# State-space layer, feed-forward block and multi-head attention with conditioned normalisation

A Trainium2 kernel in Tile, and a series of changes to it. Each change is traced through the code, then its result is given.

The first loop walks `order`, the batch and 512-row chunk pairs, and interleaves the state-space scan, the feed-forward matmuls and the attention projections, writing queries and keys (both as high and low halves) and values to DRAM tiles. The second loop counts steps `j`, eight to each block of batch, head pair and query chunk: `keep` and `across` form scores and their maximum 15 steps ahead, `exponentials` runs on ScalarE, and `weighted` multiplies by the values one step later. Finished rows are divided by their sums, projected, added to the residual and normalised by calls placed in the `due` lists, each of which runs in the order in which it was filled. Pools with a fixed number of slots hold every SBUF and PSUM tile, Tile derives the semaphores from the accesses, and `ctx.enter_context(tc.manual_schedule())` keeps the written order.

## The inputs

The reference program's inputs, by name, type and shape:

~~~text
x: float32 [2, 2048, 512]
cond_1024: float32 [2, 512]
L0_cond_Wm: float32 [512, 3072]
L0_cond_bm: float32 [3072]
L0_cond_Lam_re: float32 [128]
L0_cond_Lam_im: float32 [128]
L0_cond_B_re: float32 [128, 512]
L0_cond_B_im: float32 [128, 512]
L0_cond_C_re: float32 [512, 128]
L0_cond_C_im: float32 [512, 128]
L0_cond_D_diag: float32 [512]
L0_cond_log_step: float32 [128]
L0_cond_Wc: float32 [512, 1024]
L0_cond_bc: float32 [1024]
L0_cond_W1: float32 [512, 2048]
L0_cond_b1: float32 [2048]
L0_cond_W2: float32 [2048, 512]
L0_cond_b2: float32 [512]
L1_cond_ln_g: float32 [512]
L1_cond_ln_b: float32 [512]
L1_cond_Wg: float32 [512, 512]
L1_cond_bg: float32 [512]
L1_cond_Wb: float32 [512, 512]
L1_cond_bb: float32 [512]
L1_cond_Wqkv: float32 [1536, 512]
L1_cond_bqkv: float32 [1536]
L1_cond_Wp: float32 [512, 512]
L1_cond_bp: float32 [512]
L1_cond_W1: float32 [2048, 512]
L1_cond_b1: float32 [2048]
L1_cond_W2: float32 [512, 2048]
L1_cond_b2: float32 [512]
~~~

## The kernel

This version passes the check below. Parts that the changes do not touch are left out, as marked.

~~~python
from contextlib import ExitStack
import concourse.bass as bass
import concourse.tile as tile
from concourse import mybir
from concourse.masks import make_identity
from concourse._compat import with_exitstack
F32 = mybir.dt.float32
HALF = mybir.dt.float32r
I32 = mybir.dt.int32
AF = mybir.ActivationFunctionType
ALU = mybir.AluOpType
AX = mybir.AxisListType
PSUM = bass.MemoryType.PSUM
DRAM = bass.MemoryType.DRAM
P = 128
EPS = 1e-5
ROUND = 12582912.0
LOG2E = 1.4426950408889634
LN2_HI = 0.693359375
LN2_LO = -2.12194440e-4
TWO_OVER_PI = 0.6366197723675814
PIO2_1 = 1.5703125
PIO2_2 = 4.837512969970703125e-4
PIO2_3 = 7.54978995489188216e-8
N_MOD = 10
SHIFT_A, SCALE_A, GATE_A, SHIFT_F, SCALE_F, GATE_F, SCALE_C, SHIFT_C, GAMMA, BETA = range(N_MOD)
V_D, V_B1, V_B2, V_LNG, V_LNB, V_BQ, V_BK, V_BV, V_BP = 40, 44, 60, 64, 68, 72, 76, 80, 84
V_LRE, V_LIM, V_STEP = 88, 89, 90
N_VECS = 91
# ... lines 30 to 51 left out
):
    nc = tc.nc
    NB, L, D = x.shape
    KC = D // P
    CH = 512
    TT = CH // P
    NCH = L // CH
    FC = w1.shape[1] // P
    NH, HD = 16, 32
    NG = D // P
    NKT = L // P
    NQ = L // CH
    const = ctx.enter_context(tc.tile_pool(name="const", bufs=1))
    small = ctx.enter_context(tc.tile_pool(name="small", bufs=2))
    dpool = ctx.enter_context(tc.tile_pool(name="dpool", bufs=1, space=DRAM))
    vec = const.tile([P, N_VECS], F32, name="vec")
    nc.sync.dma_start(vec, vecs)
    cond = const.tile([P, KC, NB], F32, name="cond")
    nc.sync.dma_start(cond, condT.rearrange("(k p) b -> p k b", p=P))
    ident = const.tile([P, P], F32, name="ident")
    make_identity(nc, ident)
    cond_q = const.tile([P, KC, 32], F32, name="cond_q")
    nc.gpsimd.memset(cond_q, 0.0)
    nc.gpsimd.tensor_copy(cond_q[:, :, :NB], cond)
    four = const.tile([P, NB], F32, name="four")
    mod = const.tile([P, N_MOD, KC, NB], F32, name="mod")
    u_scale = const.tile([P, KC, NB], F32, name="u_scale")
    z_scale = const.tile([P, KC, NB], F32, name="z_scale")
    z_shift = const.tile([P, KC, NB], F32, name="z_shift")
    gate_b2 = const.tile([P, KC, NB], F32, name="gate_b2")
    r_scale = const.tile([P, KC, NB], F32, name="r_scale")
    r_shift = const.tile([P, KC, NB], F32, name="r_shift")
    s_scale = const.tile([P, KC, NB], F32, name="s_scale")
    s_shift = const.tile([P, KC, NB], F32, name="s_shift")
    x2 = [dpool.tile([L, D], F32, name=f"x2_{b}") for b in range(NB)]
    kd = [dpool.tile([2, D, L], F32, name=f"kd_{b}") for b in range(NB)]
    qd = [dpool.tile([2, D, L], F32, name=f"qd_{b}") for b in range(NB)]
    vd = [dpool.tile([L, D], F32, name=f"vd_{b}") for b in range(NB)]
    od = [dpool.tile([D, L], F32, name=f"od_{b}") for b in range(NB)]
    sd = [dpool.tile([NH, L], F32, name=f"sd_{b}") for b in range(NB)]
    invd = [dpool.tile([NH, L], F32, name=f"invd_{b}") for b in range(NB)]
    def per_feature(at):
        return vec[:, at : at + KC].unsqueeze(2).to_broadcast([P, KC, NB])
    def rsqrt(v, y, n):
        nc.vector.tensor_scalar(
            y.bitcast(I32), v.bitcast(I32), -0.5, float(0x5F3759DF), ALU.mult, ALU.add
        )
        for _ in range(3):
            a = small.tile([P, n], F32, name="rs_a", tag=f"rs_a{n}")
            nc.vector.tensor_mul(a, y, y)
            b = small.tile([P, n], F32, name="rs_b", tag=f"rs_b{n}")
            nc.vector.tensor_mul(b, a, v)
            c = small.tile([P, n], F32, name="rs_c", tag=f"rs_c{n}")
            nc.vector.tensor_scalar(c, b, -0.5, 1.5, ALU.mult, ALU.add)
            nc.vector.tensor_mul(y, y, c)
    def ln_stats(src, n, mean, rstd):
        mv = small.tile([P, n, 2], F32, name="ln_mv", tag=f"ln_mv{n}")
        for t in range(n):
            st = small.tile([P, 6], F32, name="ln_st", tag="ln_st", bufs=4)
            nc.vector.bn_stats(st, src[:, t, :])
            nc.vector.bn_aggr(mv[:, t, :], st)
        v = small.tile([P, n], F32, name="ln_v", tag=f"ln_v{n}")
        nc.vector.tensor_scalar(v, mv[:, :, 1], EPS, None, ALU.add)
        nc.vector.tensor_copy(mean, mv[:, :, 0])
        rsqrt(v, rstd, n)
    def normalise(dst, src, mean, rstd, t):
        nc.vector.tensor_scalar(
            dst, src, mean[:, t : t + 1], rstd[:, t : t + 1], ALU.subtract, ALU.mult
        )
    def to_features(dst, xn, scale, shift, b, k, psum, tag):
        pt = psum.tile([P, CH], F32, name="pt_tf", tag=tag)
        for t in range(TT):
            nc.tensor.transpose(pt[:, t * P : (t + 1) * P], xn[:, t, k * P : (k + 1) * P], ident)
        nc.scalar.activation(
            dst[:, k, :], pt, AF.Identity,
            bias=shift[:, k, b : b + 1], scale=scale[:, k, b : b + 1],
        )
    def halves(hi, lo, psum, bias):
        nc.scalar.activation(hi, psum, AF.Identity, bias=bias, scale=1.0)
        nc.vector.scalar_tensor_tensor(lo, psum, bias, hi.bitcast(F32), ALU.add, ALU.subtract)
    def along_rows(dst, cols, psum, tag):
        pt = psum.tile([P, CH], F32, name="pt_ar", tag=tag)
        for k in range(KC):
            nc.tensor.matmul(
                pt[:, k * P : (k + 1) * P], cols[k].to_broadcast([P, P]), ident,
                start=True, stop=True,
            )
        nc.scalar.copy(dst, pt)
    ctx.enter_context(tc.manual_schedule())
    early, late = ExitStack(), ExitStack()
    xnp = late.enter_context(tc.tile_pool(name="xnp", bufs=1))
    xlate = late.enter_context(tc.tile_pool(name="xlate", bufs=1))
    wlate = late.enter_context(tc.tile_pool(name="wlate", bufs=1))
    work1 = late.enter_context(tc.tile_pool(name="work", bufs=2))
    banks = [late.enter_context(tc.tile_pool(name="ps_a", bufs=1, space=PSUM))]
    banks.append(early.enter_context(tc.tile_pool(name="ps_b", bufs=1, space=PSUM)))
    ps1 = early.enter_context(tc.tile_pool(name="ps", bufs=2, space=PSUM, side="right"))
    xpool = early.enter_context(tc.tile_pool(name="xpool", bufs=1, side="right"))
    wts = early.enter_context(tc.tile_pool(name="wts", bufs=1, side="right"))
    s5c = early.enter_context(tc.tile_pool(name="s5c", bufs=1, side="right"))
    gates = early.enter_context(tc.tile_pool(name="gates", bufs=1, side="right"))
    feat = early.enter_context(tc.tile_pool(name="feat", bufs=1, side="right"))
    s5w = early.enter_context(tc.tile_pool(name="s5w", bufs=1, side="right"))
    class Banks:
        def tile(self, shape, dtype, name, tag=None):
            banks.append(banks.pop(0))
            return banks[-1].tile(shape, dtype, name=name, tag="ps")
# ... lines 159 to 162 left out
    def load_x(b, c):
        i = index[b, c] % 3
        xt[b, c] = (xlate if i == 1 else xpool).tile([P, TT, D], F32, name=f"x_{b}_{c}", tag=f"x{i}")
        nc.sync.dma_start(
            xt[b, c], x[b, c * CH : (c + 1) * CH, :].rearrange("(t p) d -> p t d", p=P)
        )
    sources = [(w_mod, 512 * i) for i in range(6)] + [(w_c, 0), (w_c, 512), (w_gT, 0), (w_bT, 0)]
    wms = {}
    def load_mod(m, pool, tag):
        src, at = sources[m]
        wms[m] = pool.tile([P, KC, D], F32, name=f"wm{m}", tag=tag)
        nc.sync.dma_start(wms[m], src[:, at : at + D].rearrange("(k p) f -> p k f", p=P))
    def modulate(pm, *ms, first=0):
        for i, m in enumerate(ms, first):
            w = wms.pop(m)
            pq = ps1.tile([P, D], F32, name="pq", tag="ph")
# ... lines 179 to 182 left out
            quarters = work1.tile([P, D], F32, name="quarters", tag="hid", bufs=3)
# ... lines 184 to 187 left out
    def modulated(pm, *ms):
        for i, m in enumerate(ms):
            at = slice(i * KC * NB, (i + 1) * KC * NB)
            nc.vector.tensor_tensor(
                mod[:, m], pm[:, at].rearrange("p (k b) -> p k b", b=NB), per_feature(4 * m), ALU.add
            )
# ... lines 194 to 196 left out
    br = s5w.tile([P, D], F32, name="br", tag="m2")
    bi = s5w.tile([P, D], F32, name="bi", tag="m3")
    c2_re = s5c.tile([P, D], F32, name="c2_re")
    c2_im = s5c.tile([P, D], F32, name="c2_im")
# ... lines 201 to 208 left out
    w1_sb = wts.tile([P, KC, FC * P], F32, name="w1_sb")
    w2_sb = wts.tile([P, FC, D], F32, name="w2_sb")
# ... lines 211 to 215 left out
    def col(name):
        return s5c.tile([P, 1], F32, name=name)
    def ts(dst, a, s1, s2, op0, op1=None):
        if op1 is None:
            nc.vector.tensor_scalar(dst, a, s1, None, op0)
        else:
            nc.vector.tensor_scalar(dst, a, s1, s2, op0, op1)
    def stt(dst, a, s, b, op0, op1):
        nc.vector.scalar_tensor_tensor(dst, a, s, b, op0, op1)
    def poly(dst, r, cs):
        ts(dst, r, cs[-1], None, ALU.mult)
        for c in reversed(cs[1:-1]):
            stt(dst, dst, c, r, ALU.add, ALU.mult)
        ts(dst, dst, cs[0], None, ALU.add)
    def exp_full(dst, a, n):
        q, k, r = col(f"{n}q"), col(f"{n}k"), col(f"{n}r")
        ts(q, a, 88.0, -87.0, ALU.min, ALU.max)
        ts(k, q, LOG2E, ROUND, ALU.mult, ALU.add)
        ts(k, k, ROUND, None, ALU.subtract)
        stt(r, k, -LN2_HI, q, ALU.mult, ALU.add)
        stt(r, k, -LN2_LO, r, ALU.mult, ALU.add)
        poly(dst, r, [1.0, 1.0, 1 / 2, 1 / 6, 1 / 24, 1 / 120, 1 / 720, 1 / 5040])
        e = s5c.tile([P, 1], I32, name=f"{n}e")
        ts(e, k, 127.0, 8388608.0, ALU.add, ALU.mult)
        nc.vector.tensor_mul(dst, dst, e.bitcast(F32))
# ... lines 241 to 267 left out
    t_re = s5c.tile([P, CH], F32, name="t_re")
    t_im = s5c.tile([P, CH], F32, name="t_im")
# ... lines 270 to 278 left out
    def phases():
        n = 1
        ta = s5w.tile([P, CH], F32, name="ta", tag="m0")
        tb = s5w.tile([P, CH], F32, name="tb", tag="m1")
        while n < CH:
            neg = s5c.tile([P, 1], F32, name="neg")
# ... lines 285 to 306 left out
    bT_re = s5c.tile([P, KC, P], F32, name="bT_re")
    bT_im = s5c.tile([P, KC, P], F32, name="bT_im")
    bb_re = s5w.tile([P, D], F32, name="bb_re", tag="m4")
    bb_im = s5w.tile([P, D], F32, name="bb_im", tag="m5")
# ... lines 311 to 317 left out
    def gate_row(b, name, cols):
        g = gates.tile([P, D], F32, name=f"{name}_{b}", tag=name)
        along_rows(g, [cols[:, k, b : b + 1] for k in range(KC)], ones, None)
        gate[b, name] = g
    def normalised(b, c):
        xc = xt[b, c]
        mean = small.tile([P, TT], F32, name="mean")
        rstd = small.tile([P, TT], F32, name="rstd")
        ln_stats(xc, TT, mean, rstd)
        xn = xnp.tile([P, TT, D], F32, name="xn")
        for t in range(TT):
            normalise(xn[:, t, :], xc[:, t, :], mean, rstd, t)
        xns[b, c] = xn
    def features(b, c, k, scale, shift, tag):
        if k == 0:
            fts[b, c] = (wlate if tag == "hT" else feat).tile([P, KC, CH], F32, name="fT", tag=tag)
        to_features(fts[b, c], xns[b, c], scale, shift, b, k, ones, None)
    def tag_of(b, c):
        return f"f{index[b, c] % 2}"
    def s5_features(b, c, k):
        features(b, c, k, u_scale, mod[:, SHIFT_A], tag_of(b, c))
    def s5_in(b, c):
        uT = fts.pop((b, c))
        bu = []
        for w in (bT_re, bT_im):
            pu = ones.tile([P, CH], F32, name="pu")
            for k in range(KC):
                nc.tensor.matmul(pu, w[:, k, :], uT[:, k, :], start=k == 0, stop=k == KC - 1)
            bu.append(pu)
        bus[b, c] = bu
    def s5_turn(b, c):
        bu = bus.pop((b, c))
        m = [s5w.tile([P, CH], F32, name=f"m{i}") for i in range(6)]
        nc.vector.tensor_mul(m[0], bu[0], t_re)
        nc.vector.tensor_mul(m[3], bu[0], t_im)
        nc.vector.tensor_mul(m[1], bu[1], t_im)
        nc.vector.tensor_mul(m[2], bu[1], t_re)
        nc.vector.tensor_add(m[0], m[0], m[1])
        nc.gpsimd.tensor_tensor(m[2], m[2], m[3], ALU.subtract)
        bus[b, c] = m
    def s5_scan(b, c):
# ... lines 359 to 370 left out
        for i, h in enumerate((h_re, h_im)):
            keep = small.tile([P, 1], F32, name=f"last{i}")
# ... lines 373 to 375 left out
    def s5_direct(b, c, tiles=range(TT)):
        xc, xn = xt[b, c], xns[b, c]
        for t in tiles:
            nc.gpsimd.tensor_tensor(xn[:, t, :], xn[:, t, :], gate[b, "r_scale"], ALU.mult)
            nc.gpsimd.tensor_tensor(xc[:, t, :], xc[:, t, :], gate[b, "r_shift"], ALU.add)
            nc.gpsimd.tensor_tensor(xc[:, t, :], xc[:, t, :], xn[:, t, :], ALU.add)
    def s5_out(b, c, t):
        xc = xt[b, c]
        h_re, h_im = hs[b, c]
        cols = slice(t * P, (t + 1) * P)
        pa = ones.tile([P, CH], F32, name="pa")
        nc.tensor.matmul(pa, h_re[:, cols], c2_re, start=True, stop=False)
        nc.tensor.matmul(pa, h_im[:, cols], c2_im, start=False, stop=True)
        g = work1.tile([P, D], F32, name="gated")
        nc.vector.tensor_mul(g, pa, gate[b, "gate_a"])
        nc.gpsimd.tensor_tensor(xc[:, t, :], xc[:, t, :], g, ALU.add)
    def ff_norm(b, c):
        normalised(b, c)
        for t in range(TT):
            nc.gpsimd.tensor_tensor(xt[b, c][:, t, :], xt[b, c][:, t, :], gate[b, "gb2"], ALU.add)
    def ff_features(b, c, k):
        features(b, c, k, z_scale, z_shift, tag_of(b, c))
    def ff_first(b, c, f):
        ph = ps1.tile([P, CH], F32, name="ph")
        for k in range(KC):
            nc.tensor.matmul(
                ph, w1_sb[:, k, f * P : (f + 1) * P], fts[b, c][:, k, :], start=k == 0, stop=k == KC - 1
            )
        hids[f] = work1.tile([P, CH], F32, name="hid", bufs=3)
        nc.scalar.activation(
            hids[f], ph, AF.Gelu_apprx_tanh, bias=vec[:, V_B1 + f : V_B1 + f + 1], scale=1.0
        )
    def ff_second(b, c, f):
        if f == 0:
            pos[b, c] = ps1.tile([P, TT, D], F32, name="po", bufs=1)
        hid = hids.pop(f)
        for t in range(TT):
            nc.tensor.matmul(
                pos[b, c][:, t, :], hid[:, t * P : (t + 1) * P], w2_sb[:, f, :],
                start=f == 0, stop=f == FC - 1,
            )
    def ff_out(b, c):
        xc, po = xt[b, c], pos.pop((b, c))
        for t in range(TT):
            g = work1.tile([P, D], F32, name="gated")
            nc.vector.tensor_mul(g, po[:, t, :], gate[b, "gate_f"])
            nc.gpsimd.tensor_tensor(xc[:, t, :], xc[:, t, :], g, ALU.add)
    def at_norm(b, c):
        normalised(b, c)
        xc = xt.pop((b, c))
        for t in range(TT):
            nc.gpsimd.tensor_tensor(xc[:, t, :], xc[:, t, :], bp_row, ALU.add)
        nc.sync.dma_start(x2[b][c * CH : (c + 1) * CH, :].rearrange("(t p) d -> p t d", p=P), xc)
    def at_features(b, c, k):
        features(b, c, k, s_scale, s_shift, "hT")
    def at_heads(b, c, i):
        w, bias, dst = ((wk, V_BK, kd[b]), (wq, V_BQ, qd[b]))[i // KC]
        g, hT = i % KC, fts[b, c]
        at = slice(c * CH, (c + 1) * CH)
        pk = ones.tile([P, CH], F32, name="pk")
# ... lines 436 to 439 left out
        hi = work1.tile([P, CH], HALF, name="hi")
        lo = work1.tile([P, CH], HALF, name="lo", bufs=1)
        halves(hi, lo, pk, vec[:, bias + g : bias + g + 1])
        nc.sync.dma_start(dst[0, g * P : (g + 1) * P, at], hi.bitcast(F32))
        nc.sync.dma_start(dst[1, g * P : (g + 1) * P, at], lo.bitcast(F32))
    def at_values(b, c, t):
        pv = ones.tile([P, CH], F32, name="pv")
        for k in range(KC):
            nc.tensor.matmul(
                pv, fts[b, c][:, k, t * P : (t + 1) * P], wv[:, k, :], start=k == 0, stop=k == KC - 1
            )
        vt = work1.tile([P, D], F32, name="vt", tag="gated")
        nc.vector.tensor_add(vt, pv, bv_row)
        nc.sync.dma_start(vd[b][c * CH + t * P : c * CH + (t + 1) * P, :], vt)
    def s5_gates(b):
        gate_row(b, "r_scale", r_scale)
        gate_row(b, "r_shift", r_shift)
        gate_row(b, "gate_a", mod[:, GATE_A])
    start = order[0]
    spare = ps1.tile([P, TT, D], F32, name="spare", tag="po", bufs=1)
    modulate(spare[:, 0], SHIFT_A, SCALE_A)
    for dst, src in ((bT_re, bb_re), (bT_im, bb_im)):
        pb = ones.tile([P, CH], F32, name="pb")
        for k in range(KC):
            nc.tensor.transpose(pb[:, k * P : (k + 1) * P], src[:, k * P : (k + 1) * P], ident)
        nc.scalar.copy(dst.rearrange("p k q -> p (k q)"), pb)
    modulate(spare[:, 1], GATE_A)
    normalised(*start)
# ... lines 468 to 487 left out
    tmp = small.tile([P, KC, NB], F32, name="zs")
# ... lines 489 to 504 left out
    for name, src in (("wk", w_kT), ("wq", w_qT), ("wv", w_vT)):
        w = wlate.tile([P, KC, D], F32, name=name)
# ... lines 507 to 509 left out
    bv_row = wlate.tile([P, D], F32, name="bv_row")
    bp_row = wlate.tile([P, D], F32, name="bp_row")
    def rest_of_mod():
        pm = ones.tile([P, 2 * KC * NB], F32, name="pm")
        modulate(pm, GAMMA, BETA)
        modulated(pm, GAMMA, BETA)
        nc.vector.tensor_mul(s_scale, mod[:, GAMMA], per_feature(V_LNG))
        nc.vector.tensor_mul(s_shift, mod[:, GAMMA], per_feature(V_LNB))
        nc.vector.tensor_add(s_shift, s_shift, mod[:, BETA])
    def rows_of_biases():
        along_rows(bv_row, [vec[:, V_BV + k : V_BV + k + 1] for k in range(KC)], ones, None)
        along_rows(bp_row, [vec[:, V_BP + k : V_BP + k + 1] for k in range(KC)], ones, None)
    for i, now in enumerate(order):
        due = {(f, h): [] for f in range(FC + 1) for h in range(2)}
        ahead = order[i + 1] if i + 1 < len(order) else None
        behind = order[i - 1] if i else None
        def quarters_from(f, what, chunk):
            for k in range(KC):
                due[f + k // 2, k % 2].append((what, *chunk, k))
        if i == 0:
            due[1, 1].append((rest_of_mod,))
            due[2, 1].append((rows_of_biases,))
        if behind:
            due[0, 1].append((at_norm, *behind))
            quarters_from(2, at_features, behind)
            for j in range(2 * KC):
                due[4 + j, 1].append((at_heads, *behind, j))
            for t in range(TT):
                if ahead:
                    due[12 + t, 1].append((at_values, *behind, t))
        if ahead:
            if ahead[1] == 0:
                due[3, 0].append((s5_gates, ahead[0]))
                due[3, 1].append((gate_row, ahead[0], "gb2", gate_b2))
            due[3, 1].append((normalised, *ahead))
            quarters_from(5, s5_features, ahead)
            due[7, 1].append((s5_in, *ahead))
            due[7, 1].append((s5_turn, *ahead))
            due[8, 1].append((s5_scan, *ahead))
            due[8, 1].append((s5_direct, *ahead))
            quarters_from(10, s5_out, ahead)
            due[12, 0].append((ff_norm, *ahead))
            quarters_from(14, ff_features, ahead)
        if i + 2 < len(order):
            due[3, 1].append((load_x, *order[i + 2]))
        def run_due(at):
            for what, *args in due[at]:
                what(*args)
        for f in range(FC):
            ff_first(*now, f)
            run_due((f, 0))
            if f:
                ff_second(*now, f - 1)
            run_due((f, 1))
        ff_second(*now, FC - 1)
        ff_out(*now)
        if ahead and ahead[0] != now[0]:
            gate_row(ahead[0], "gate_f", mod[:, GATE_F])
    early.close()
    banks.pop(1 if banks[0].name == "ps_a" else 0)
    left = []
    for chunk in order[-2:]:
        for t in range(TT):
            left.append((at_values, *chunk, t))
    for j in range(2 * KC):
        left.insert(TT + j, (at_heads, *order[-1], j))
    for k in range(KC):
        left.insert(TT + k, (at_features, *order[-1], k))
    NX = 10
    NY = NKT - NX
    YW = NY * P // 2
    kpools = [ctx.enter_context(tc.tile_pool(name="kpool0", bufs=2, side="right"))]
    qpool = ctx.enter_context(tc.tile_pool(name="qpool", bufs=4, side="right"))
    ring = ctx.enter_context(tc.tile_pool(name="ring", bufs=21, side="right"))
    rows_r = ctx.enter_context(tc.tile_pool(name="rows_r", bufs=2, side="right"))
    ps = ctx.enter_context(tc.tile_pool(name="ps2", bufs=1, space=PSUM, side="right"))
    dsum = ctx.enter_context(tc.tile_pool(name="dsum", bufs=3, space=DRAM))
    ISQ = 1.0 / float(D) ** 0.5
    NPAIR = NH // 2
# ... lines 589 to 593 left out
    for n, (b, p, _) in enumerate(blocks):
        if (b, p) not in pairs:
            pairs.append((b, p))
            opens.append(n)
    pair_of = [pairs.index((b, p)) for b, p, _ in blocks]
    kst, qst, shifts, runs, tops = {}, {}, {}, {}, {}
    kept, probs, outs, ends = {}, {}, {}, {}
    def load_k(i):
        b, p = pairs[i]
        for e in range(2):
            f = slice(HD * (2 * p + e), HD * (2 * p + e + 1))
            ks = kpools[i % 2].tile([P, L], HALF, name="ks")
            for r in range(4):
                nc.sync.dma_start(ks[32 * r : 32 * r + 32, :].bitcast(F32), kd[b][r % 2, f, :])
            kst[i, e] = ks
    def load_q(n):
        b, p, c = blocks[n]
        qs = qpool.tile([P, 2, CH], HALF, name="qs")
        for e in range(2):
            f = slice(HD * (2 * p + e), HD * (2 * p + e + 1))
            for i in range(4):
                at = slice(32 * i, 32 * i + 32)
                nc.sync.dma_start(qs[at, e, :].bitcast(F32), qd[b][i // 2, f, c * CH : (c + 1) * CH])
        qst[n] = qs
    def load_v(i):
        b, p = pairs[i]
        for e in range(2):
            f = slice(HD * (2 * p + e), HD * (2 * p + e + 1))
            nc.sync.dma_start(vst[i % 2][:, :, 2 * e, :], vd[b][:, f].rearrange("(t p) d -> p t d", p=P))
    def raw_scores(n, kt):
        s = ps.tile([P, 2, CH], F32, name="s", bufs=2)
        for e in range(2):
            nc.tensor.matmul(
                s[:, e, :], kst[pair_of[n], e][:, kt * P : (kt + 1) * P], qst[n][:, e, :],
                start=True, stop=True,
            )
        return s
    def keep(n, kt):
        s = raw_scores(n, kt)
        x = ring.tile([P, 2, CH], F32, name="x")
        nc.scalar.copy(x, s)
        kept[n, kt] = x
        if kt == 1:
            runs[n] = rows_r.tile([P, 2, CH], F32, name="run")
        if kt > 0:
            nc.vector.tensor_tensor(runs[n], s, kept[n, 0] if kt == 1 else runs[n], ALU.max)
    def across(n, e, t):
        if (e, t) == (0, 0):
            tops[n] = small.tile([P, 2 * TT, 2], F32, name="top", bufs=3)
        m = ps.tile([P, 2, CH], F32, name="m")
        for i in range(2):
            k = NX * P + i * YW
            nc.tensor.matmul(
                m[:, i, :YW], qst[n][:, e, t * P : (t + 1) * P], kst[pair_of[n], e][:, k : k + YW],
                start=True, stop=True,
            )
        j = e * TT + t
        nc.vector.tensor_reduce(tops[n][:, j, 0:1], m[:, :, :YW], AX.XY, ALU.max, negate=True)
    def turn_run(n, e):
        pt = ps.tile([P, TT, P], F32, name="pt_run", tag="pt")
        for t in range(TT):
            nc.tensor.transpose(pt[:, t, :], runs[n][:, e, t * P : (t + 1) * P], ident)
        nc.vector.tensor_reduce(tops[n][:, e * TT : (e + 1) * TT, 1], pt, AX.X, ALU.max, negate=True)
        if e == 1:
            neg = small.tile([P, 2 * TT], F32, name="neg", bufs=3)
            nc.vector.tensor_reduce(neg, tops[n], AX.X, ALU.min)
            tops[n] = neg
            runs.pop(n)
    def spread(n):
        pt = ps.tile([P, CH], F32, name="pt_neg", tag="pt")
        nc.tensor.transpose(pt[: 2 * TT, :P], tops.pop(n), ident)
        row = small.tile([2 * TT, P], F32, name="neg_row")
        nc.scalar.copy(row, pt[: 2 * TT, :P])
        flat = dsum.tile([1, 2 * CH], F32, name="flat")
        nc.sync.dma_start(flat.rearrange("o (t p) -> (o t) p", p=P), row)
        shift = rows.tile([P, 2, CH], F32, name="shift")
        nc.sync.dma_start(shift.rearrange("p e q -> p (e q)"), flat.to_broadcast([P, 2 * CH]))
        shifts[n] = shift
    def take_off(n, kt):
        x = kept[n, kt]
        nc.gpsimd.tensor_tensor(x, x, shifts[n], ALU.add)
    def make(n, kt):
        s = raw_scores(n, kt)
        x = ppool.tile([P, 2, CH], F32, name="pT")
        nc.vector.tensor_tensor(x, s, shifts[n], ALU.add)
        kept[n, kt] = x
    def exponentials(n, kt):
        x = kept.pop((n, kt))
        nc.scalar.activation(x, x, AF.Exp)
        probs[n, kt] = x
    def weighted(n, kt, first, final):
        if first:
            outs[n] = ps_o.tile([P, CH], F32, name="o")
# ... lines 687 to 693 left out
        if final:
            b, p, c = blocks[n]
            raw = work.tile([P, CH], F32, name="raw")
# ... lines 697 to 701 left out
            for e in range(2):
                j = 2 * p + e
                if n == len(blocks) - 1:
                    dst = ends["o"][1][64 + HD * e : 64 + HD * e + HD, 1, :]
                else:
                    dst = od[b][HD * j : HD * j + HD, cols]
                nc.sync.dma_start(dst, raw[96 * e : 96 * e + 32, :])
    held, ending = {}, {}
    def last_rows(b):
        g_row = rows.tile([P, D], F32, name="g_row", bufs=1)
        along_rows(g_row, [s_scale[:, k, b : b + 1] for k in range(KC)], ps, "pt")
        t_row = rows.tile([P, D], F32, name="t_row", bufs=1)
        along_rows(t_row, [s_shift[:, k, b : b + 1] for k in range(KC)], ps, "pt")
        ending[b] = g_row, t_row
    def fetch_sums(b, c, heads=slice(0, NH), width=64):
        src = sd[b][heads, c * CH : (c + 1) * CH].rearrange("h (s i) -> h s i", i=width)
        sm = small.tile([P, 64], F32, name="sm")
        rows_used = src.shape[0] * src.shape[1]
        nc.sync.dma_start(sm[:rows_used, :width], src)
        held[b, c, "sm"] = sm[:rows_used, :width]
    def invert(b, c, heads=slice(0, NH), width=64):
        sm = held.pop((b, c, "sm"))
        nc.vector.reciprocal(sm, sm)
        nc.sync.dma_start(invd[b][heads, c * CH : (c + 1) * CH].rearrange("h (s i) -> h s i", i=width), sm)
    def fetch(b, qt):
        at = slice(qt * P, (qt + 1) * P)
        o4 = work.tile([P, NG, P], F32, name="o4")
        nc.sync.dma_start(o4, od[b][:, at].rearrange("(g r) q -> r g q", r=P))
        by = work.tile([P, NG, P], F32, name="by")
        heads = invd[b][:, at].rearrange("(g j) q -> j g q", j=4)
        for j in range(4):
            nc.sync.dma_start(
                by[32 * j : 32 * j + 32, :, :], heads[j : j + 1, :, :].to_broadcast([32, NG, P])
            )
        xr = work.tile([P, D], F32, name="xr", bufs=3)
        nc.sync.dma_start(xr, x2[b][at, :])
        held[b, qt] = o4, by, xr
    def divide(b, qt):
        o4, by, xr = held[b, qt]
        nc.gpsimd.tensor_tensor(o4, o4, by, ALU.mult)
        held[b, qt] = o4, xr
    def project(b, qt, groups=tuple(range(NG))):
        o4, h, *py = held[b, qt]
        if py:
            py = py[0]
        elif len(groups) == NG:
            py = ps.tile([P, 2, CH], F32, name="py2", tag="m")[:, 0, :]
        else:
            py = ps.tile([P, CH], F32, name="py", tag="pt")
        for g in groups:
            nc.tensor.matmul(py, o4[:, g, :], wp[:, g, :], start=g == 0, stop=g == NG - 1)
        held[b, qt] = o4, h, py
        if groups[-1] == NG - 1:
            held[b, qt] = h, moments(h, py)
    def moments(h, py):
        nc.vector.tensor_add(h, py, h)
        st = small.tile([P, 6], F32, name="st3")
        nc.vector.bn_stats(st, h)
        mv = small.tile([P, 2], F32, name="mv3", bufs=4)
        nc.vector.bn_aggr(mv, st)
        return mv
    def deviation(b, qt):
        h, mv = held[b, qt]
        w = ps.tile([P, 3], F32, name="dev", tag="pt")
        v, c = w[:, 0:1], w[:, 1:2]
        half = small.tile([P, 1], F32, name="half3")
        y = small.tile([P, 1], F32, name="scale3", bufs=3)
        nc.vector.tensor_scalar(v, mv[:, 1:2], EPS, None, ALU.add)
        nc.vector.tensor_scalar(half, v, -0.5, None, ALU.mult)
        nc.vector.tensor_scalar(
            y.bitcast(I32), v.bitcast(I32), -0.5, float(0x5F3759DF), ALU.mult, ALU.add
        )
        for _ in range(3):
            nc.vector.tensor_scalar(c, y, y, half, ALU.mult, ALU.mult)
            nc.vector.scalar_tensor_tensor(y, c, 1.5, y, ALU.add, ALU.mult)
        shift = small.tile([P, 1], F32, name="shift3", bufs=3)
        nc.vector.tensor_scalar(c, mv[:, 0:1], y, None, ALU.mult)
        nc.vector.tensor_scalar(shift, c, -1.0, None, ALU.mult)
        held[b, qt] = h, y, shift
    def last_norm(b, qt):
        h, scale, shift = held[b, qt]
        z = ps.tile([P, CH], F32, name="z", tag="pt")
        nc.scalar.activation(z, h, AF.Identity, bias=shift, scale=scale)
        y = work.tile([P, D], F32, name="y")
        nc.vector.tensor_tensor(y, z, ending[b][0], ALU.mult)
        held[b, qt] = h, y
    def close(b, qt):
        h, y = held.pop((b, qt))
        nc.gpsimd.tensor_tensor(h, h, ending[b][1], ALU.add)
        nc.gpsimd.tensor_tensor(y, y, h, ALU.add)
        nc.sync.dma_start(out[b, qt * P : (qt + 1) * P, :], y)
    LB, LC = NB - 1, NQ - 1
    def spare(name):
        return ring.tile([P, 2, CH], F32, name=name, tag="x")
    def end_fetch():
        cols = slice(LC * CH, (LC + 1) * CH)
        ends["o"] = [spare("o01"), spare("o23")]
        ends["by"] = [spare("by01"), spare("by23")]
        ends["h"] = [spare("h01"), spare("h23")]
        for g in range(NG - 1):
            nc.sync.dma_start(ends["o"][g // 2][:, g % 2, :], od[LB][g * P : g * P + P, cols])
            end_divisors(range(4 * g, 4 * g + 4))
        for t in range(TT):
            at = slice((LC * TT + t) * P, (LC * TT + t + 1) * P)
            nc.sync.dma_start(ends["h"][t // 2][:, t % 2, :], x2[LB][at, :])
    def end_fetch_more():
        cols = slice(LC * CH, (LC + 1) * CH)
        nc.sync.dma_start(ends["o"][1][: P // 2, 1, :], od[LB][D - P : D - P // 2, cols])
    def end_divisors(heads):
        cols = slice(LC * CH, (LC + 1) * CH)
        for j in heads:
            at = slice(HD * (j % 4), HD * (j % 4) + HD)
            nc.sync.dma_start(
                ends["by"][j // 8][at, j // 4 % 2, :], invd[LB][j : j + 1, cols].to_broadcast([HD, CH])
            )
    def end_divide(g):
        o, by = ends["o"][g // 2][:, g % 2, :], ends["by"][g // 2][:, g % 2, :]
        nc.gpsimd.tensor_tensor(o, o, by, ALU.mult)
    def end_project(groups):
        if "py" not in ends:
            ends["py"] = [ps.tile([P, 2, CH], F32, name="py4", tag="s", bufs=2) for _ in range(2)]
        for t in range(TT):
            for g in groups:
                nc.tensor.matmul(
                    ends["py"][t // 2][:, t % 2, :], ends["o"][g // 2][:, g % 2, t * P : (t + 1) * P],
                    wp[:, g, :], start=g == 0, stop=g == NG - 1,
                )
    def end_last():
        late = slice(NH - 4, NH)
        fetch_sums(LB, LC, late, 32)
        invert(LB, LC, late, 32)
        end_divisors(range(NH - 4, NH))
        o, by = ends["o"][1][:, 1, :], ends["by"][1][:, 1, :]
        nc.vector.tensor_tensor(o, o, by, ALU.mult)
        end_project([NG - 1])
        g_row, t_row = ending[LB]
        mv = small.tile([P, TT, 2], F32, name="mv4")
        for t in range(TT):
            h, py = ends["h"][t // 2][:, t % 2, :], ends["py"][t // 2][:, t % 2, :]
            nc.vector.tensor_add(h, py, h)
            st = small.tile([P, 6], F32, name="st3")
            nc.vector.bn_stats(st, h)
            nc.vector.bn_aggr(mv[:, t, :], st)
        v = small.tile([P, TT], F32, name="v4")
        scale = small.tile([P, TT], F32, name="scale4")
        shift = small.tile([P, TT], F32, name="shift4")
        nc.vector.tensor_scalar(v, mv[:, :, 1], EPS, None, ALU.add)
        rsqrt(v, scale, TT)
        nc.vector.scalar_tensor_tensor(shift, mv[:, :, 0], -1.0, scale, ALU.mult, ALU.mult)
        for t in range(TT):
            qt = LC * TT + t
            h = ends["h"][t // 2][:, t % 2, :]
            y = ends["o"][t // 2][:, t % 2, :]
            nc.scalar.activation(y, h, AF.Identity, bias=shift[:, t : t + 1], scale=scale[:, t : t + 1])
            nc.gpsimd.tensor_tensor(h, h, t_row, ALU.add)
            nc.vector.tensor_tensor(y, y, g_row, ALU.mult)
            nc.vector.tensor_tensor(y, y, h, ALU.add)
            nc.sync.dma_start(out[LB, qt * P : (qt + 1) * P, :], y)
    AHEAD = 15
    NP = 8
    twice = (3, 7)
    keeps, m = [], 0
    for i in range(NP):
        w = 2 if i in twice else 1
        keeps.append(list(range(m, m + w)))
        m += w
    uses, kx, ky = [], 0, NX
    for i in range(NP):
        if (i + AHEAD) % NP in twice:
            uses.append([kx, kx + 1])
            kx += 2
        else:
            uses.append([kx, ky])
            kx += 1
            ky += 1
    assert m == NX and kx == NX and ky == NKT
    due = {}
    def after(j, what, *args):
        due.setdefault(j, []).append((what, args))
    N = len(blocks)
    FIRST = -AHEAD - 8
    OPEN = -4
    for i, n in enumerate(opens):
        free = NP * (max(m for m in range(N) if pair_of[m] == i - 2) + 1) if i > 1 else FIRST
        after(max(free, NP * n - AHEAD - 12), load_k, i)
        after(max(OPEN, NP * n - 9), load_v, i)
    for n in range(N):
        after(max(FIRST + 1 + n, NP * n - AHEAD - 6), load_q, n)
        after(NP * n - AHEAD + NP + 1, turn_run, n, 0)
        after(NP * n - AHEAD + NP + 3, turn_run, n, 1)
        after(NP * n - AHEAD + NP + 4, spread, n)
    for b in range(NB):
        for c in range(NQ):
            j = NP * (blocks.index((b, NPAIR - 1, c)) + 1) + 1
            if (b, c) == (LB, LC):
                most = slice(0, NH - 4)
                j = NP * (N - 1) - 2
                after(j - 3, fetch_sums, b, c, most)
                after(j - 1, invert, b, c, most)
                after(j + 1, end_fetch)
                after(NP * (N - 1) + 3, end_fetch_more)
                for g in range(NG - 1):
                    after(j + 5 + g, end_divide, g)
                after(NP * N + 2, end_project, list(range(NG - 1)))
                after(NP * N + 20, end_last)
                continue
            after(j, fetch_sums, b, c)
            after(j + 2, invert, b, c)
            if c == 0:
                after(j + 2, last_rows, b) if b == LB else after(NP * (NPAIR * NQ * (b + 1) + 2), last_rows, b)
            for t in range(TT):
                qt = c * TT + t
                if b == LB:
                    k = j + 3 + 2 * t
                    after(k + 3, project, b, qt)
                else:
                    k = NP * (NPAIR * NQ * (b + 1) + 2 + 3 * qt // 2) + 3
                    for g in range(NG):
                        after(k + 3 + g, project, b, qt, (g,))
                last = k + 3 if b == LB else k + 6
                after(k, fetch, b, qt)
                after(k + 2, divide, b, qt)
                after(last + 1, deviation, b, qt)
                after(last + 2, last_norm, b, qt)
                after(last + 3, close, b, qt)
    def run_due(j):
        for what, args in due.pop(j, ()):
            what(*args)
    def block_at(j):
        n, i = divmod(j, NP)
        return (n, i) if 0 <= n < N else (None, i)
    for j in range(FIRST, NP * N + 2):
        if j == OPEN:
            assert not left
            late.close()
            fixed = ctx.enter_context(tc.tile_pool(name="fixed", bufs=1))
            kpools.append(ctx.enter_context(tc.tile_pool(name="kpool1", bufs=2)))
            ppool = ctx.enter_context(tc.tile_pool(name="ppool", bufs=2))
            rows = ctx.enter_context(tc.tile_pool(name="rows", bufs=2))
            work = ctx.enter_context(tc.tile_pool(name="work2", bufs=2))
            ps_o = ctx.enter_context(tc.tile_pool(name="ps_o", bufs=1, space=PSUM))
            vst = [fixed.tile([P, NKT, 3, HD], F32, name=f"v{i}") for i in range(2)]
            for v in vst:
                nc.gpsimd.memset(v[:, :, 1, :], 1.0)
            wp = fixed.tile([P, KC, D], F32, name="wp")
        if j == 2:
            nc.sync.dma_start(wp, w_pT.rearrange("(k p) f -> p k f", p=P))
        if j == NP:
            nc.gpsimd.tensor_scalar(wp, wp, ISQ, None, ALU.mult)
        run_due(j)
        n, i = block_at(j + AHEAD)
        todo = list(keeps[i]) if n is not None else []
        now, k = block_at(j)
        if now is not None and uses[k][1] >= NX:
# ... lines 956 to 960 left out
        for kt in todo:
            keep(n, kt)
        if j == -AHEAD - 1:
            at_norm(*order[-1])
            pieces = TT
        elif -AHEAD <= j < -AHEAD + 2:
            pieces = 2
        elif j >= -AHEAD + 2:
            pieces = -(-len(left) // (OPEN - j)) if j < OPEN else 0
        else:
            pieces = 0
        for _ in range(pieces):
            what, *args = left.pop(0)
            what(*args)
        if now is not None:
            exponentials(now, uses[k][1])
        n, i = block_at(j + 1)
        if n is not None:
            for kt in uses[i]:
                if kt < NX:
                    take_off(n, kt)
        n, i = block_at(j - 1)
        if n is not None:
            for h, kt in enumerate(uses[i]):
                weighted(n, kt, i == 0 and h == 0, i == NP - 1 and h == 1)
    for j in sorted(due):
        run_due(j)
def kernel(**inputs):
    import numpy as np
# ... lines 990 to 993 left out
    def cols(v):
        return v.reshape(-1, P).T
    wqkv = a[o + "Wqkv"].reshape(16, 32, 3, 512)
    bqkv = a[o + "bqkv"].reshape(16, 32, 3)
# ... lines 998 to 1026 left out
    args = [
        nc.dram_tensor(k, v.shape, mybir.dt.from_np(v.dtype), kind="ExternalInput").ap()
        for k, v in feeds.items()
    ]
    args.append(nc.dram_tensor("out_0", a["x"].shape, F32, kind="ExternalOutput").ap())
# ... lines 1032 to 1035 left out
~~~

## The check

Each version is built for the chip and then run in the instruction-level simulator with its race detector on. The run must end, and the outputs must be finite and agree with the reference within bounds. A version can fail by a data race (a PSUM bank conflict among them), a semaphore race, a deadlock, NaN or inf, wrong values, a read of memory that it has not written, or a refusal by the build. The simulator fills memory that was never written with NaN and refuses most reads of bytes that still belong to an earlier tile. Tile gives a tile its slot at its first write; tiles of one tag take their slots in the order in which the code first writes them, while other ready work may be reordered; a deadlock over slots is found when the kernel is built.

## Change 1, to the kernel above

~~~diff
--- before.py
+++ after.py
@@ -442,14 +442,18 @@
         halves(hi, lo, pk, vec[:, bias + g : bias + g + 1])
         nc.sync.dma_start(dst[0, g * P : (g + 1) * P, at], hi.bitcast(F32))
         nc.sync.dma_start(dst[1, g * P : (g + 1) * P, at], lo.bitcast(F32))
-    def at_values(b, c, t):
+    def at_values(b, c, t, beside_norm=False):
         pv = ones.tile([P, CH], F32, name="pv")
         for k in range(KC):
             nc.tensor.matmul(
                 pv, fts[b, c][:, k, t * P : (t + 1) * P], wv[:, k, :], start=k == 0, stop=k == KC - 1
             )
         vt = work1.tile([P, D], F32, name="vt", tag="gated")
-        nc.vector.tensor_add(vt, pv, bv_row)
+        if beside_norm:
+            nc.scalar.copy(vt, pv)
+            nc.gpsimd.tensor_tensor(vt, vt, bv_row, ALU.add)
+        else:
+            nc.vector.tensor_add(vt, pv, bv_row)
         nc.sync.dma_start(vd[b][c * CH + t * P : c * CH + (t + 1) * P, :], vt)
     def s5_gates(b):
         gate_row(b, "r_scale", r_scale)
@@ -570,7 +574,7 @@
     left = []
     for chunk in order[-2:]:
         for t in range(TT):
-            left.append((at_values, *chunk, t))
+            left.append((at_values, *chunk, t, chunk != order[-1]))
     for j in range(2 * KC):
         left.insert(TT + j, (at_heads, *order[-1], j))
     for k in range(KC):
@@ -751,44 +755,54 @@
         for g in groups:
             nc.tensor.matmul(py, o4[:, g, :], wp[:, g, :], start=g == 0, stop=g == NG - 1)
         held[b, qt] = o4, h, py
-        if groups[-1] == NG - 1:
-            held[b, qt] = h, moments(h, py)
-    def moments(h, py):
+    def moments(b, qt):
+        o4, h, py = held[b, qt]
         nc.vector.tensor_add(h, py, h)
         st = small.tile([P, 6], F32, name="st3")
         nc.vector.bn_stats(st, h)
         mv = small.tile([P, 2], F32, name="mv3", bufs=4)
         nc.vector.bn_aggr(mv, st)
-        return mv
-    def deviation(b, qt):
-        h, mv = held[b, qt]
-        w = ps.tile([P, 3], F32, name="dev", tag="pt")
-        v, c = w[:, 0:1], w[:, 1:2]
-        half = small.tile([P, 1], F32, name="half3")
-        y = small.tile([P, 1], F32, name="scale3", bufs=3)
-        nc.vector.tensor_scalar(v, mv[:, 1:2], EPS, None, ALU.add)
-        nc.vector.tensor_scalar(half, v, -0.5, None, ALU.mult)
-        nc.vector.tensor_scalar(
-            y.bitcast(I32), v.bitcast(I32), -0.5, float(0x5F3759DF), ALU.mult, ALU.add
-        )
-        for _ in range(3):
+        held[b, qt] = h, o4.rearrange("p g q -> p (g q)"), mv
+    def add_t(b, qt):
+        h, ht, *_ = held[b, qt]
+        nc.gpsimd.tensor_tensor(ht, h, ending[b][1], ALU.add)
+    def deviation(b, qt, part):
+        h, ht, mv, *w = held[b, qt]
+        if part == 0:
+            dev = ps.tile([P, 3], F32, name="dev", tag="pt")
+            half = small.tile([P, 1], F32, name="half3")
+            y = small.tile([P, 1], F32, name="scale3", bufs=3)
+            v = dev[:, 0:1]
+            nc.vector.tensor_scalar(v, mv[:, 1:2], EPS, None, ALU.add)
+            nc.vector.tensor_scalar(half, v, -0.5, None, ALU.mult)
+            nc.vector.tensor_scalar(
+                y.bitcast(I32), v.bitcast(I32), -0.5, float(0x5F3759DF), ALU.mult, ALU.add
+            )
+        else:
+            dev, half, y = w
+        c = dev[:, 1:2]
+        for _ in range(1 + part):
             nc.vector.tensor_scalar(c, y, y, half, ALU.mult, ALU.mult)
             nc.vector.scalar_tensor_tensor(y, c, 1.5, y, ALU.add, ALU.mult)
-        shift = small.tile([P, 1], F32, name="shift3", bufs=3)
-        nc.vector.tensor_scalar(c, mv[:, 0:1], y, None, ALU.mult)
-        nc.vector.tensor_scalar(shift, c, -1.0, None, ALU.mult)
-        held[b, qt] = h, y, shift
+        if part == 0:
+            held[b, qt] = h, ht, mv, dev, half, y
+        else:
+            shift = small.tile([P, 1], F32, name="shift3", bufs=3)
+            nc.vector.tensor_scalar(c, mv[:, 0:1], y, None, ALU.mult)
+            nc.vector.tensor_scalar(shift, c, -1.0, None, ALU.mult)
+            held[b, qt] = h, ht, y, shift
     def last_norm(b, qt):
-        h, scale, shift = held[b, qt]
-        z = ps.tile([P, CH], F32, name="z", tag="pt")
-        nc.scalar.activation(z, h, AF.Identity, bias=shift, scale=scale)
+        h, ht, scale, shift = held[b, qt]
         y = work.tile([P, D], F32, name="y")
-        nc.vector.tensor_tensor(y, z, ending[b][0], ALU.mult)
-        held[b, qt] = h, y
+        nc.scalar.activation(y, h, AF.Identity, bias=shift, scale=scale)
+        held[b, qt] = h, ht, y
     def close(b, qt):
-        h, y = held.pop((b, qt))
-        nc.gpsimd.tensor_tensor(h, h, ending[b][1], ALU.add)
-        nc.gpsimd.tensor_tensor(y, y, h, ALU.add)
+        h, ht, y = held.pop((b, qt))
+        if b == LB:
+            ht = h
+            nc.gpsimd.tensor_tensor(h, h, ending[b][1], ALU.add)
+        nc.gpsimd.tensor_tensor(y, y, ending[b][0], ALU.mult)
+        nc.gpsimd.tensor_tensor(y, y, ht, ALU.add)
         nc.sync.dma_start(out[b, qt * P : (qt + 1) * P, :], y)
     LB, LC = NB - 1, NQ - 1
     def spare(name):
@@ -878,6 +892,8 @@
     due = {}
     def after(j, what, *args):
         due.setdefault(j, []).append((what, args))
+    def closing(j, what, *args):
+        due.setdefault(j + 0.5, []).append((what, args))
     N = len(blocks)
     FIRST = -AHEAD - 8
     OPEN = -4
@@ -914,16 +930,21 @@
                 if b == LB:
                     k = j + 3 + 2 * t
                     after(k + 3, project, b, qt)
+                    after(k + 3, moments, b, qt)
                 else:
                     k = NP * (NPAIR * NQ * (b + 1) + 2 + 3 * qt // 2) + 3
                     for g in range(NG):
                         after(k + 3 + g, project, b, qt, (g,))
+                    closing(k + 6, moments, b, qt)
                 last = k + 3 if b == LB else k + 6
                 after(k, fetch, b, qt)
                 after(k + 2, divide, b, qt)
-                after(last + 1, deviation, b, qt)
-                after(last + 2, last_norm, b, qt)
-                after(last + 3, close, b, qt)
+                closing(last + 1, deviation, b, qt, 0)
+                closing(last + (1 if b == LB else 2), deviation, b, qt, 1)
+                after(last + (3 if b == LB else 4), last_norm, b, qt)
+                after(last + (3 if b == LB else 5), close, b, qt)
+                if b != LB:
+                    after(last + 2, add_t, b, qt)
     def run_due(j):
         for what, args in due.pop(j, ()):
             what(*args)
@@ -974,6 +995,7 @@
             what(*args)
         if now is not None:
             exponentials(now, uses[k][1])
+        run_due(j + 0.5)
         n, i = block_at(j + 1)
         if n is not None:
             for kt in uses[i]:
~~~

This change splits the final norm into `moments`, a two-part `deviation`, `add_t`, `last_norm` and `close`, reuses `o4` for `ht`, adds half-step scheduling, and moves some `at_values` bias adds to GpSimd. Two things are to be checked: whether no other tile of tag "pt" is first written between the two parts that use `dev`, and whether `o4` stays live, after `project` reads it, until `close` reads `ht`.

Pool `ps2` has `bufs=1`, so tag "pt" is one slot. For `b != LB`, `k` is 3 modulo 8, which puts part 0 at `k + 7.5` and part 1 at `k + 8.5`, residues 2.5 and 3.5. `turn_run` falls on 2 and 4, `spread` on 5, `py` opens on 6, and `moments` reads it on 1.5. `last_rows(LB)` falls on 3, but after block 28 of that batch, while the preceding batch's last tile starts at block 2 + 22 = 24. For `LB` both parts share one key, back to back. Nothing of the tag comes between them.

`project` reads `o4` until `k + 6`, and `moments` then keeps a view of it as `ht`. `add_t` writes that view at `k + 8` and `close` reads it at `k + 11`. Of the two slots, this one is wanted again when `3 * qt // 2` has grown by 3, at `k + 24`. For `LB`, `close` sets `ht = h`, so `o4` ends with `project` at `k + 3`, ahead of its reuse at `k + 4`.

Verdict: it passes the check.

Result: the version passed the check.

## Change 2, on top of change 1

~~~diff
--- before.py
+++ after.py
@@ -449,11 +449,7 @@
                 pv, fts[b, c][:, k, t * P : (t + 1) * P], wv[:, k, :], start=k == 0, stop=k == KC - 1
             )
         vt = work1.tile([P, D], F32, name="vt", tag="gated")
-        if beside_norm:
-            nc.scalar.copy(vt, pv)
-            nc.gpsimd.tensor_tensor(vt, vt, bv_row, ALU.add)
-        else:
-            nc.vector.tensor_add(vt, pv, bv_row)
+        nc.vector.tensor_add(vt, pv, bv_row)
         nc.sync.dma_start(vd[b][c * CH + t * P : c * CH + (t + 1) * P, :], vt)
     def s5_gates(b):
         gate_row(b, "r_scale", r_scale)
@@ -899,8 +895,8 @@
     OPEN = -4
     for i, n in enumerate(opens):
         free = NP * (max(m for m in range(N) if pair_of[m] == i - 2) + 1) if i > 1 else FIRST
-        after(max(free, NP * n - AHEAD - 12), load_k, i)
-        after(max(OPEN, NP * n - 9), load_v, i)
+        after(max(free, NP * n - AHEAD - 7) if i > 1 else max(FIRST, NP * n - AHEAD - 7), load_k, i)
+        after(max(OPEN + 2, NP * n - 9), load_v, i)
     for n in range(N):
         after(max(FIRST + 1 + n, NP * n - AHEAD - 6), load_q, n)
         after(NP * n - AHEAD + NP + 1, turn_run, n, 0)
~~~

This change returns every `at_values` bias add to one Vector instruction and issues `load_k` and the first `load_v` at later steps. Two things are to be checked: whether `load_k` and `load_v` still fill `ks` and `vst` before `keep`, `across` and `weighted` read them, and whether each `pv` bank and `vt` slot in `at_values` is released before the next tile of its tag needs it.

`keep` takes `block_at(j + AHEAD)` with `AHEAD = 15`, so block `n` starts there at step `8n - 15`. `keep` and `across` both look up `qst[n]`, which `load_q` sets at `8n - 21` or later. For the pair that opens at `n`, `load_k` is due at `8n - 22`; from the third pair on, with four blocks to a pair, `free` is `8n - 32` (`8n - 24` for the last pair, which opens at block 59) and does not delay it. `load_v` moves only for `n = 0`, from step -4 to -2, after `vst` is made at `OPEN`. `weighted` takes `block_at(j - 1)` and starts at step 1. Both fills precede their readers.

In `at_values` four matmuls write `pv`, and `nc.vector.tensor_add(vt, pv, bv_row)` is its only reader. After `early.close()` one bank is left, so the next tile's first matmul waits for that add, which needs only work already issued and a `vt` slot. Tag "gated" has two slots; a `vt` frees its slot with its DMA into `vd`, which needs only the add, and an earlier `g` frees its slot with a GpSimd add already issued. Every wait points at earlier work, so no circle forms.

Verdict: it passes the check.

Result: the version passed the check.

## Change 3, on top of change 1

~~~diff
--- before.py
+++ after.py
@@ -762,10 +762,9 @@
         nc.vector.bn_stats(st, h)
         mv = small.tile([P, 2], F32, name="mv3", bufs=4)
         nc.vector.bn_aggr(mv, st)
-        held[b, qt] = h, o4.rearrange("p g q -> p (g q)"), mv
-    def add_t(b, qt):
-        h, ht, *_ = held[b, qt]
+        ht = o4.rearrange("p g q -> p (g q)")
         nc.gpsimd.tensor_tensor(ht, h, ending[b][1], ALU.add)
+        held[b, qt] = h, ht, mv
     def deviation(b, qt, part):
         h, ht, mv, *w = held[b, qt]
         if part == 0:
@@ -792,15 +791,9 @@
             nc.vector.tensor_scalar(shift, c, -1.0, None, ALU.mult)
             held[b, qt] = h, ht, y, shift
     def last_norm(b, qt):
-        h, ht, scale, shift = held[b, qt]
+        h, ht, scale, shift = held.pop((b, qt))
         y = work.tile([P, D], F32, name="y")
         nc.scalar.activation(y, h, AF.Identity, bias=shift, scale=scale)
-        held[b, qt] = h, ht, y
-    def close(b, qt):
-        h, ht, y = held.pop((b, qt))
-        if b == LB:
-            ht = h
-            nc.gpsimd.tensor_tensor(h, h, ending[b][1], ALU.add)
         nc.gpsimd.tensor_tensor(y, y, ending[b][0], ALU.mult)
         nc.gpsimd.tensor_tensor(y, y, ht, ALU.add)
         nc.sync.dma_start(out[b, qt * P : (qt + 1) * P, :], y)
@@ -899,8 +892,8 @@
     OPEN = -4
     for i, n in enumerate(opens):
         free = NP * (max(m for m in range(N) if pair_of[m] == i - 2) + 1) if i > 1 else FIRST
-        after(max(free, NP * n - AHEAD - 12), load_k, i)
-        after(max(OPEN, NP * n - 9), load_v, i)
+        after(max(free, NP * n - AHEAD - 7) if i > 1 else max(FIRST, NP * n - AHEAD - 7), load_k, i)
+        after(max(OPEN + 2, NP * n - 9), load_v, i)
     for n in range(N):
         after(max(FIRST + 1 + n, NP * n - AHEAD - 6), load_q, n)
         after(NP * n - AHEAD + NP + 1, turn_run, n, 0)
@@ -942,9 +935,6 @@
                 closing(last + 1, deviation, b, qt, 0)
                 closing(last + (1 if b == LB else 2), deviation, b, qt, 1)
                 after(last + (3 if b == LB else 4), last_norm, b, qt)
-                after(last + (3 if b == LB else 5), close, b, qt)
-                if b != LB:
-                    after(last + 2, add_t, b, qt)
     def run_due(j):
         for what, args in due.pop(j, ()):
             what(*args)
~~~

This change folds `add_t` into `moments` for every batch, folds `close` into `last_norm`, and issues `load_k` and the first `load_v` later. Two things are to be checked: whether the two `o4` slots, now holding `ht` until `last_norm` for batch `LB` too, can be released for the later `fetch` calls without a cycle, and whether `load_k` fills `ks` before its first reader.

For `LB`, `k` grows by 2 per tile and tag `o4` has two slots, so the second `fetch` after a tile wants its slot at `k + 4`. `moments` writes `ht` there at `k + 3`, and `last_norm` reads it at `last + 3`, which is `k + 6`; that `fetch` waits. `last_norm` needs `h`, fetched at `k` and summed at `k + 3`, the scale and shift from `k + 4.5`, `ending[b]` and a `y` slot, none of them from the waiting `fetch`.

The later tile's `divide` is due at `k + 6` too. The loop appends the earlier tile's `last_norm` to that list first, so under `tc.manual_schedule()` GpSimd meets `nc.gpsimd.tensor_tensor(y, y, ht, ALU.add)` before the multiply on the new `o4`. The read runs, the slot is freed and the DMA follows. Other batches read at `k + 10` and reuse at `k + 24`.

`load_k` is due at `8n - 22`, since from the third pair on `free` is `8n - 32` with four blocks to a pair (`8n - 24` for the last pair, which opens at block 59). `load_q` follows at `8n - 21` and `keep` at `8n - 15`, so `ks` is filled first.

Verdict: it passes the check.

Result: the version passed the check.

## Change 4, on top of change 3

~~~diff
--- before.py
+++ after.py
@@ -449,11 +449,7 @@
                 pv, fts[b, c][:, k, t * P : (t + 1) * P], wv[:, k, :], start=k == 0, stop=k == KC - 1
             )
         vt = work1.tile([P, D], F32, name="vt", tag="gated")
-        if beside_norm:
-            nc.scalar.copy(vt, pv)
-            nc.gpsimd.tensor_tensor(vt, vt, bv_row, ALU.add)
-        else:
-            nc.vector.tensor_add(vt, pv, bv_row)
+        nc.vector.tensor_add(vt, pv, bv_row)
         nc.sync.dma_start(vd[b][c * CH + t * P : c * CH + (t + 1) * P, :], vt)
     def s5_gates(b):
         gate_row(b, "r_scale", r_scale)
@@ -762,8 +758,10 @@
         nc.vector.bn_stats(st, h)
         mv = small.tile([P, 2], F32, name="mv3", bufs=4)
         nc.vector.bn_aggr(mv, st)
-        ht = o4.rearrange("p g q -> p (g q)")
-        nc.gpsimd.tensor_tensor(ht, h, ending[b][1], ALU.add)
+        ht = h
+        if b != LB:
+            ht = o4.rearrange("p g q -> p (g q)")
+            nc.gpsimd.tensor_tensor(ht, h, ending[b][1], ALU.add)
         held[b, qt] = h, ht, mv
     def deviation(b, qt, part):
         h, ht, mv, *w = held[b, qt]
@@ -794,6 +792,8 @@
         h, ht, scale, shift = held.pop((b, qt))
         y = work.tile([P, D], F32, name="y")
         nc.scalar.activation(y, h, AF.Identity, bias=shift, scale=scale)
+        if b == LB:
+            nc.gpsimd.tensor_tensor(h, h, ending[b][1], ALU.add)
         nc.gpsimd.tensor_tensor(y, y, ending[b][0], ALU.mult)
         nc.gpsimd.tensor_tensor(y, y, ht, ALU.add)
         nc.sync.dma_start(out[b, qt * P : (qt + 1) * P, :], y)
~~~

This change lets batch `LB` add its shift row in place to `h` inside `last_norm` instead of into `o4`, and returns all `at_values` bias adds to Vector. Two things are to be checked: whether the activation into `y` reads `h` before the in-place add and the row enters each output exactly once, and whether `o4`, `xr` and `y` slots are released in time for later `fetch` and `last_norm` calls.

In `last_norm`, `nc.scalar.activation(y, h, ...)` stands before the `LB` add into `h`, and Tile orders that write after the read of the same tile. For `LB`, `moments` sets `ht = h` and does not add the row, so `y` later takes `h` with the row in it. For the other batches `moments` writes `h` plus the row into `o4`, `h` stays plain, and `y` takes `ht`. Each output receives the row once.

For `LB` the last reader of `o4` is `project` at `k + 3`; with two slots and `k` growing by 2, the slot is wanted at `k + 4`. `xr` has three slots and is wanted again at `k + 6`, where the earlier tile's `last_norm` was appended to the list before that `fetch`. `y` has two slots; its output DMA is issued at `k + 6` and its reuse comes at `k + 10`. The other batches finish with `o4` at `k + 10`, and the `fetch` two tiles on comes at `k + 24`. Every release precedes the demand for it.

Verdict: it passes the check.

Result: the version passed the check.

## Change 5, on top of change 1

~~~diff
--- before.py
+++ after.py
@@ -899,8 +899,8 @@
     OPEN = -4
     for i, n in enumerate(opens):
         free = NP * (max(m for m in range(N) if pair_of[m] == i - 2) + 1) if i > 1 else FIRST
-        after(max(free, NP * n - AHEAD - 12), load_k, i)
-        after(max(OPEN, NP * n - 9), load_v, i)
+        after(max(free, NP * n - AHEAD - 7) if i > 1 else max(FIRST, NP * n - AHEAD - 7), load_k, i)
+        after(max(OPEN + 2, NP * n - 9), load_v, i)
     for n in range(N):
         after(max(FIRST + 1 + n, NP * n - AHEAD - 6), load_q, n)
         after(NP * n - AHEAD + NP + 1, turn_run, n, 0)
~~~

This change issues `load_k` nearer to the first use of each pair and the first `load_v` two steps after `OPEN`. Two things are to be checked: whether each `ks` is written after the last reader of pair `i - 2` and before `keep` or `across` reads it, and whether `load_v` fills `vst` from complete `vd` rows before `weighted` reads it.

Each `kpools[i % 2]` has two slots, filled by the two `ks` of a pair, so pair `i` reuses those of pair `i - 2`. `exponentials(now, uses[k][1])` pops what `make` stored, so the last scores of a block are formed by the end of its own eight steps, before `free`. With four blocks to a pair `free` is `8n - 32` from the third pair on (`8n - 24` for the last pair, which opens at block 59), and `load_k` runs at `8n - 22`. `load_q` sets `qst[n]`, which `keep` and `across` both look up, at `8n - 21`, and `keep` starts at `8n - 15`. Pair 0 loads at step -22. Pair 1 opens at block 4 and loads at step 10, after `kpools` gains its second pool at `OPEN`.

`left` holds 20 calls, and `assert not left` at `OPEN = -4` stands after the last `at_values`. Only pair 0's `load_v` moves, to step -2. It reads `vd`, a tile of `dpool`, so Tile makes its DMA wait for the row writes. `weighted` takes `block_at(j - 1)` and first runs at step 1, after the fill.

Verdict: it passes the check.

Result: the version passed the check.

## Change 6, on top of change 3

~~~diff
--- before.py
+++ after.py
@@ -794,6 +794,8 @@
         h, ht, scale, shift = held.pop((b, qt))
         y = work.tile([P, D], F32, name="y")
         nc.scalar.activation(y, h, AF.Identity, bias=shift, scale=scale)
+        if b == LB:
+            nc.gpsimd.tensor_tensor(h, h, ending[b][1], ALU.add)
         nc.gpsimd.tensor_tensor(y, y, ending[b][0], ALU.mult)
         nc.gpsimd.tensor_tensor(y, y, ht, ALU.add)
         nc.sync.dma_start(out[b, qt * P : (qt + 1) * P, :], y)
@@ -934,7 +936,7 @@
                 after(k + 2, divide, b, qt)
                 closing(last + 1, deviation, b, qt, 0)
                 closing(last + (1 if b == LB else 2), deviation, b, qt, 1)
-                after(last + (3 if b == LB else 4), last_norm, b, qt)
+                after(last + 4, last_norm, b, qt)
     def run_due(j):
         for what, args in due.pop(j, ()):
             what(*args)
~~~

This change adds, for batch `LB`, an in-place add of the shift row to `h` in `last_norm`, and runs that function at `last + 4` for all batches. Two things are to be checked: whether the output `y` receives the shift row exactly once through `ht`, and whether the `xr` and `o4` slots held until the later `last_norm` can be released for the `fetch` calls that reuse them.

`moments` writes `h` plus `ending[b][1]` into the view `ht` of `o4`. `last_norm` reads `h` in the activation, then adds the row to `h` in place, and nothing reads that `h` afterwards. `y` is scaled and takes `ht`, so the row arrives once; the added line is dead work.

For `LB`, `k` grows by 2 per tile. The third tile's `fetch`, at the first tile's `k + 4`, needs an `o4` slot, and the first two tiles hold both. The first slot is freed when GpSimd runs `nc.gpsimd.tensor_tensor(y, y, ht, ALU.add)`, now at `last + 4 = k + 7`. The third tile's `divide` is due at `k + 6`, so under `tc.manual_schedule()` it precedes that read; the Trainium skill's page "PSUM — Partial Sum Buffer" calls GpSimd's queue strict FIFO.

`divide` waits for the DMA into the third `o4`, the DMA for a slot, the slot for the first tile's read, and the read stands behind `divide`. The second slot is freed only at `k + 9`, and the `xr` reuse comes at `k + 6`, after this `fetch`. The circle is closed.

Verdict: it deadlocks.

Result: the version deadlocked.

~~~text
DeadlockException: Deadlock detected!
Tile o4_19951 (needed by I-19952, InstDMACopy from kernel.py::733) is waiting for a slot of tag 'o4' (without tag= or offset=, a tile's tag is its name) of pool 'work2' (bufs=2); all of that tag's slots are held by o4_19822, o4_19885.
If the tiles on a line above must be live at the same time, raise bufs= for their tag or give some of them another tag.
  line 1046, in kernel: with tile.TileContext(nc) as tc:
~~~

## Change 7, to the kernel above

~~~diff
--- before.py
+++ after.py
@@ -883,8 +883,8 @@
     OPEN = -4
     for i, n in enumerate(opens):
         free = NP * (max(m for m in range(N) if pair_of[m] == i - 2) + 1) if i > 1 else FIRST
-        after(max(free, NP * n - AHEAD - 12), load_k, i)
-        after(max(OPEN, NP * n - 9), load_v, i)
+        after(max(free, NP * n - AHEAD - 7) if i > 1 else max(FIRST, NP * n - AHEAD - 7), load_k, i)
+        after(max(OPEN + 2, NP * n - 9), load_v, i)
     for n in range(N):
         after(max(FIRST + 1 + n, NP * n - AHEAD - 6), load_q, n)
         after(NP * n - AHEAD + NP + 1, turn_run, n, 0)
~~~

This change moves the `load_k` calls to later steps and the earliest `load_v` from `OPEN` to `OPEN + 2`, leaving all arithmetic alone. Two things are to be checked: whether `load_v` writes `vst` before the first `weighted` of its pair and after the last one of the pair it replaces, and whether `load_k` has set `kst` before any `raw_scores` or `across` call looks it up.

`NP * n - 9` exceeds `OPEN + 2 = -2` for every `n` above 0, so only pair 0's `load_v` moves, from step -4 to -2. `vst` is made at `OPEN`, before that step's `run_due(j)`, and its first use by `weighted`, through `block_at(j - 1)`, comes at step 1. Pair 0 replaces no earlier pair. Pair `i` overwrites the tile of pair `i - 2`; with four blocks to a pair, the last `weighted` of that pair runs at `8n - 32` (at `8n - 24` for the last pair, which opens at block 59), the fill at `8n - 9` and the first reader at `8n + 1`. The order holds on both sides.

`raw_scores` and `across` look up `kst` together with `qst[n]`. `load_q` stores `qst[n]` at `max(FIRST + 1 + n, NP * n - AHEAD - 6)`, which is step -21 for block 0 and `8n - 21` for later ones. `load_k` is now due at `8n - 22`, since from the third pair on `free` is `8n - 32` (`8n - 24` for the last pair, which opens at block 59), and for pair 0 at `max(-23, -22) = -22`. `keep` starts at `8n - 15`. `kst` is therefore set one step before the query tile that the same lookups need.

Verdict: it passes the check.

Result: the version passed the check.
